# A change to a kernel

A Trainium2 kernel in raw Bass. Each change is traced through the code before it is run; then its result is given, and at the end why.

## The inputs

From the reference program:

~~~python
kernel_name = 'mk_adaln_d1_jaxref_r4_93bb07'
~~~

The reference program's inputs, by name, type and shape:

~~~text
L0_attn_x: float32 [4, 1024, 256]
L0_attn_Wq: float32 [256, 256]
L0_attn_Wk: float32 [256, 256]
L0_attn_Wv: float32 [256, 256]
L0_attn_Wo: float32 [256, 256]
L0_ffn_gate_w: float32 [16, 256]
L0_ffn_w_gate: float32 [16, 256, 128]
L0_ffn_w_up: float32 [16, 256, 128]
L0_ffn_w_down: float32 [16, 128, 256]
L0_ffn_ws_gate: float32 [256, 128]
L0_ffn_ws_up: float32 [256, 128]
L0_ffn_ws_down: float32 [128, 256]
L0_c: float32 [4, 256]
L0_wmod: float32 [256, 1536]
~~~

## The kernel

This version passes the check below. Parts that the changes do not touch are left out, as marked.

~~~python
from contextlib import ExitStack
import concourse.bass as bass
from concourse import mybir
ALU = mybir.AluOpType
ACT = mybir.ActivationFunctionType
AX = mybir.AxisListType
F32 = mybir.dt.float32
BF16 = mybir.dt.bfloat16
I32 = mybir.dt.int32
U32 = mybir.dt.uint32
ds = bass.ds
SP, PE = mybir.EngineType.SP, mybir.EngineType.PE
P = 128
MASKED = -1e30
EPS = 1e-5
SATURATED = 16.6355
UNROLL = 4
SPARE = 2 * UNROLL
def bass_adaln_attention_moe(nc, x, wq, wk, wv, wo, gate_w, w_gate, w_up, w_down, ws_gate, ws_up,
                             ws_down, cond, w_mod, out):
    B, T, D = x.shape
    NE, _, M = w_gate.shape
    H, SINKS, WINDOW = 16, 4, 128
    DH = D // H
    SCALE = DH ** -0.5
    TOPK, ROUTE_SCALE = 2, 2.5
    C = D // P
    CH = H // C
    HG = H // 4
    TPB = T // P
    TILES = B * TPB
    GROUP = 4
    GPB = TPB // GROUP
    CAP = B * T // P + 1
    MAX_TILES = (B * T * TOPK - NE) // P + NE
    MAX_TILES += -MAX_TILES % UNROLL
    MIN_TILES = B * T * TOPK // P
    TABLE = MAX_TILES + UNROLL
    ROWS = (NE * CAP + SPARE) * P
    NB = B * SINKS
    DA = DH + 1
    DX = D + 2
    PAD = 2.0 ** 20
    NR = NE + 2 * M
    assert WINDOW == P and D == 2 * P and M == P and H * SINKS == 64
    with ExitStack() as ctx:
        def sb(name, shape, dt=F32):
            return ctx.enter_context(nc.sbuf_tensor(name, shape, dt))
        def sem(name):
            return ctx.enter_context(nc.semaphore(name))
        slots = nc.dram_tensor("slots", (ROWS, DX), F32, kind="Internal").ap()
        ys = nc.dram_tensor("ys", (TOPK * B * T + TABLE * P, D), F32, kind="Internal").ap()
        mod_rows_out = nc.dram_tensor("mod_rows_out", (B, 4 * D), F32, kind="Internal").ap()
        bank = [ctx.enter_context(nc.psum_tensor(f"bank{i}", [P, 512], F32)) for i in range(8)]
        ident = sb("ident", [P, P])
        ident_b = sb("ident_b", [P, P], BF16)
        before_b = sb("before_b", [P, P], BF16)
        ones_b = sb("ones_b", [P, P], BF16)
        causal_b = sb("causal_b", [P, P], BF16)
        small_mask_b = sb("small_mask_b", [NB, B * H * SINKS], BF16)
# ... lines 61 to 94 left out
        GA, SB_, CB, GB = range(4)
        NORMED = slice(0, 2), slice(2, TPB - 1), slice(TPB - 1, TPB)
# ... lines 97 to 99 left out
        def norm_no(b, n):
            return norms.index(f"{n}{b}") + 1
        PT_BANK = 6, 6, 4, 6, 5
# ... lines 103 to 145 left out
        sg = sb("sg", [P, UNROLL, M])
        act_sb = sb("act_sb", [P, UNROLL, M])
        act_t = sb("act_t", [P, UNROLL, P])
        logit = sb("logit", [P, TPB, NE])
        top_v = sb("top_v", [P, TPB, 8])
        top_i = sb("top_i", [P, TPB, 8], U32)
        top_if = sb("top_if", [P, GROUP, TOPK])
        hot = sb("hot", [P, TOPK, GROUP, NE])
        mask_b = sb("mask_b", [P, GROUP, NE], BF16)
        mask_sum = sb("mask_sum", [P, NE])
        counted_b = sb("counted_b", [P, 2, NE], BF16)
        place = sb("place", [P, GROUP, NE])
        at_place = sb("at_place", [P, TOPK, GROUP, NE])
        slot_f = sb("slot_f", [P, TOPK, GROUP])
        slot_i = sb("slot_i", [P, TOPK, TPB], I32)
        val_all = sb("val_all", [P, TOPK, TILES])
        e_neg = sb("e_neg", [P, TOPK * TILES])
        score = sb("score", [P, TOPK, TILES])
        total = sb("total", [P, TILES])
        w_tok = sb("w_tok", [P, TOPK * TILES])
        steps_no = sb("steps_no", [P, TABLE])
        row_no = sb("row_no", [P, CAP - 1])
        n_e = sb("n_e", [P, NE])
        over = sb("over", [P, NE, CAP - 1])
        nt_e = sb("nt_e", [P, NE])
        ones_row = sb("ones_row", [P, NE])
        end_e = sb("end_e", [P, NE])
        tile_e = sb("tile_e", [P, TABLE])
        jump = sb("jump", [1, NE])
        past = wmod_flat[:, 0:TABLE * NE].rearrange("p (t e) -> p t e", e=NE)
        past_jump = wmod_flat[0:1, TABLE * NE:2 * TABLE * NE].rearrange("p (t e) -> p t e", e=NE)
        past_rows = sb("past_rows", [1, TABLE])
        n_over = sb("n_over", [1, MAX_TILES // UNROLL])
        n_fours = sb("n_fours", [1, 1])
        tab = sb("tab", [1, 2 * TABLE], I32)
        misc = sb("misc", [1, NE + 1], I32)
        xt = p_flat[:, 0:UNROLL * DX].rearrange("p (k d) -> p k d", d=DX)
        pt_flat = pt_win[:].rearrange("p h n -> p (h n)")
        y_sb = pt_flat[:, 0:UNROLL * D].rearrange("p (k d) -> p k d", d=D)
        row_f = sb("row_f", [P, UNROLL])
        row_all = sb("row_all", [P, TABLE], I32)
        row_i = sb("row_i", [P, UNROLL], I32)
        QUAD = 4
        RING = NE * C * 2 * M // (QUAD * TOPK * D)
        got = w_gu[:].rearrange("p (t n d) -> p t n d", n=TOPK, d=D)
        names = """
        ld_cond ld_wmod ld_small ld_wqk ld_wv ld_ws ld_exp x_small pad_dmas
        const setup_t cond_ready mod_ps mod_rows mod_ready col_ps
        col_ready mod_out mod_in sm_gate_ps sm_gate_sb
        sm_veps sm_rs sm_xnr sm_chain sm_hr sm_proj sm_vps sm_kqr sm_vr sm_log sm_sub sm_exp sm_ptp sm_ptr
        sm_ops sm_or sm_otp sm_otr sm_out sm_done
        at_ch at_xn at_xnt at_h at_q at_k at_v at_qs at_ks at_vs at_log at_sub
        at_exp at_pt at_pts at_o at_on at_ot at_ots at_out at_x
        ln_ch ln_veps ln_rstd h_cent h_ready wsd_ready
        tr_ps tr_sb gu_ps tanh_ready act_ch act_ready aps_ready act_t_sb y_ps y_added lg_ready top_ch rt_ch masks rank_ps
        rank_read slots_ready
        cnt_ps tb tables row_copied waited_apart e_ready part_ready both_ready gated_ready out_ready saved
        """.split()
        S = {n: sem(n) for n in names}
        ld_x = [sem(f"ld_x{b}") for b in range(B)]
        (xt_in, ex_tr_ps, ex_ht, ex_gu_ps, ex_silu, ex_act_sb, ex_at_ps, ex_at_sb, ex_y_ps, ex_y_sb, row_ready,
         y_out, got_in) = [
            [sem(f"{n}{k}") for k in range(UNROLL)] for n in """
            xt_in ex_tr_ps ex_ht ex_gu_ps ex_silu ex_act_sb ex_at_ps ex_at_sb ex_y_ps ex_y_sb row_ready
            y_out got_in""".split()]
        scattered = [sem(f"scattered{j}") for j in range(0, TPB, 2)]
        def xcols(t):
            return xs[:, ds(t * D, D)]
        def mbc(b, kind, n=1):
            return mod_bc[:, ds(b * (4 * D) + kind * D, n * D)]
        class Chain:
            def __init__(self, eng, s, i=0, per=0, at=0):
                self.eng, self.s, self.i, self.per, self.n = eng, s, i, per, at
            def done(self, ins, alone=False):
                ins.then_inc(self.s, 1)
                self.n += 1
                wait = wait_apart if alone else type(self.eng).wait_ge
                wait(self.eng, self.s, self.i * self.per + self.n)
        def wait_apart(eng, s, value):
            eng.wait_ge(s, value)
            if not isinstance(value, int):
                eng.sem_inc(S["waited_apart"], 1)
        def pad_experts(eng, engine, first):
            rows = nc.values_load_multi_w_load_instructions(
                misc[0:1, first:first + NE // 2], (engine,), min_val=0, max_val=ROWS - P,
                skip_runtime_bounds_check_because="a count of at most all tokens, on its expert's first row")[1]
            for row in rows:
                eng.dma_start(slots[ds(row, P), :], pads[:]).then_inc(S["pad_dmas"], 16)
        def tile_count(eng):
            last4 = eng.value_load(misc[0:1, NE:NE + 1], min_val=MIN_TILES // UNROLL - 1,
                                   max_val=MAX_TILES // UNROLL - 1)
            return last4, eng.snap(last4 + 1)
        def table(engine, first, n, top):
            return nc.values_load_multi_w_load_instructions(
                tab[0:1, ds(first, n)], (engine,), min_val=0, max_val=top,
                skip_runtime_bounds_check_because="the experts' numbers and tiles are clamped where the table is made")[1]
# ... lines 242 to 292 left out
            def load(row, k):
                sp.dma_start(xt[:, k, :], slots[ds(row, P), :]).then_inc(xt_in[k], 16)
# ... lines 295 to 306 left out
            def load_rows(q):
                at = q % RING * QUAD
                sp.dma_start(got[:, at:at + QUAD, :, :],
                             ys[q * QUAD * TOPK * P:(q + 1) * QUAD * TOPK * P, :]
                             .rearrange("(t p n) d -> p t n d", t=QUAD, n=TOPK)).then_inc(got_in[q % RING], 16)
# ... lines 312 to 323 left out
        def _(pool):
# ... lines 325 to 357 left out
            c.done(pool.affine_select(out=before_b[:], in_=before_b[:], pattern=[[-1, P]], compare_op=ALU.is_ge,
                                      fill=1.0, base=0, channel_multiplier=1))
            c.done(pool.memset(ones_b[:], 1.0))
            c.done(pool.memset(v_aug[:], 1.0))
            c.done(pool.memset(counted_b[:], 0.0))
            c.done(pool.memset(pads[:], 0.0))
            c.done(pool.memset(pads[:, D:D + 1], PAD))
            c.done(pool.iota(token2[:], pattern=[[2 * P, TILES]], base=0, channel_multiplier=2,
                             allow_small_or_imprecise_dtypes=True))
            c.done(pool.iota(pad_row[:], pattern=[[P, TABLE]], base=TOPK * B * T, channel_multiplier=1,
                             allow_small_or_imprecise_dtypes=True))
            c.done(pool.memset(ones_row[:], 1.0))
            c.done(pool.iota(expert_no[:], pattern=[[1, NE]], base=0, channel_multiplier=0,
                             allow_small_or_imprecise_dtypes=True))
            c.done(pool.iota(expert_row[:], pattern=[[CAP * P, NE]], base=0, channel_multiplier=0,
                             allow_small_or_imprecise_dtypes=True))
            c.done(pool.iota(steps_no[:], pattern=[[1, TABLE]], base=0, channel_multiplier=0,
                             allow_small_or_imprecise_dtypes=True))
            c.done(pool.iota(row_no[:], pattern=[[P, CAP - 1]], base=0, channel_multiplier=0,
                             allow_small_or_imprecise_dtypes=True))
            assert c.n == N_CONST
            def rsqrt(b, n, r):
                pool.wait_ge(S["ln_veps"], norm_no(b, n))
                pool.tensor_tensor(rstd[:, r], veps[:, r], minus_half[:, r], ALU.pow).then_inc(S["ln_rstd"], 1)
            def scatter(j):
                for k in range(TOPK):
                    pool.indirect_dma_start(
                        out=slots, out_offset=bass.IndirectOffsetOnAxis(ap=slot_i[:, k, j:j + 1], axis=0),
                        in_=h_sb[:, j, :], in_offset=None).then_inc(scattered[j // 2], 16)
            def norms_ahead(b):
                pool.wait_ge(S["ln_veps"], norm_no(b, "a"))
                pool.tensor_tensor(at_rs[:, 1:2], at_rs[:, 0:1], minus_half[:, 0:1], ALU.pow)\
                    .then_inc(S["ln_rstd"], 1)
                rsqrt(b, 0, NORMED[0])
# ... lines 392 to 394 left out
            for b in range(B):
                rsqrt(b, 1, NORMED[1])
                if b > 0:
                    pool.wait_ge(S["slots_ready"], b * GPB)
                    scatter(GROUP)
                    scatter(GROUP + 1)
                    pool.wait_ge(S["y_ps"], b * TPB)
                pool.tensor_tensor(wsd_gated[:], wsd_sb[:], mbc(b, GB), ALU.mult).then_inc(S["wsd_ready"], 1)
                if b > 0:
                    scatter(GROUP + 2)
                    scatter(GROUP + 3)
                pool.wait_ge(S["slots_ready"], b * GPB + 1)
                scatter(0)
                if b + 1 < B:
# ... lines 409 to 412 left out
                scatter(3)
            pool.wait_ge(S["slots_ready"], B * GPB)
            for j in range(GROUP, TPB):
                scatter(j)
            pool.wait_ge(S["tables"], 2)
            last4, fours = tile_count(pool)
            def put(t, k, u, n):
                wait_apart(pool, row_ready[k], n * 2)
                if u is not None:
                    wait_apart(pool, y_out[k], u * 16)
                pool.tensor_copy(row_i[:, k:k + 1], row_all[:, ds(t, 1)]).then_inc(S["row_copied"], 1)
                wait_apart(pool, ex_y_sb[k], n)
                wait_apart(pool, S["row_copied"], t + 1)
                pool.indirect_dma_start(out=ys, out_offset=bass.IndirectOffsetOnAxis(ap=row_i[:, k:k + 1], axis=0),
                                        in_=y_sb[:, k, :], in_offset=None).then_inc(y_out[k], 16)
# ... lines 428 to 438 left out
        def _(act):
# ... lines 440 to 444 left out
            act.wait_ge(S["ld_cond"], 16)
            act.activation(cond_act[:], cond_in[:], ACT.Silu).then_inc(S["cond_ready"], 1)
            act.wait_ge(S["setup_t"], 1)
            copy(cond_t[:].rearrange("p c b -> p (c b)"), bank[0][:, 0:C * B]).then_inc(S["cond_ready"], 1)
# ... lines 449 to 457 left out
            def tanh(b, j):
                act.wait_ge(S["gu_ps"], b * TPB + j)
                act.activation(sg[:, (j - 1) % UNROLL, :], bank[1][:, NE:NE + M], ACT.Tanh, scale=0.5)\
                    .then_inc(S["tanh_ready"], 1)
            def act_copy(b, j):
                act.wait_ge(S["aps_ready"], b * TPB + j - 1)
                copy(act_t[:, (j - 2) % UNROLL, :], bank[2][:, 0:P]).then_inc(S["act_t_sb"], 1)
            def h_copy(b, j):
                act.wait_ge(S["tr_ps"], b * TPB + j + 1)
                copy(ht[:, j % UNROLL, :, :].rearrange("p c n -> p (c n)"), bank[0][:, 0:D]).then_inc(S["tr_sb"], 1)
            def at_exp(b, g):
                act.wait_ge(S["at_sub"], b * (HG + 1) + g + 1)
                if g == HG:
                    act.activation(p_sink[:], p_sink[:], ACT.Exp, scale=SCALE).then_inc(S["at_exp"], 1)
                    return
                for i in range(4):
                    h = 4 * g + i
                    last = act.activation(p_win[:, h, :], bank[4 + g % 2][:, i * P:(i + 1) * P], ACT.Exp, scale=SCALE,
                                          bias=less_max[:, h:h + 1])
                last.then_inc(S["at_exp"], 1)
            def at_probs(b, g):
                act.wait_ge(S["at_pt"], b * (HG + 1) + g + 1)
                if g < HG:
                    copy(pt_win[:, 4 * g:4 * g + 4, :].rearrange("p h n -> p (h n)"), bank[PT_BANK[g]][:])\
                        .then_inc(S["at_pts"], 1)
                else:
                    copy(pt_sink[:], bank[PT_BANK[g]][0:H * SINKS, 0:P]).then_inc(S["at_pts"], 1)
            def second_keys(b, heads):
                for i in heads:
                    last = act.activation(kt_bd[:, 1, i, :], bank[4][:, 2 * P:3 * P], ACT.Copy,
                                          scale=own_rows[:, i:i + 1])
                if i == CH - 1:
                    last.then_inc(S["at_qs"], 1)
# ... lines 491 to 498 left out
                    elif j == 2:
                        at_probs(b, 0)
                    elif j == 3:
                        at_probs(b, 1)
                    elif j == 4:
                        at_probs(b, 3)
                        at_probs(b, 4)
                    elif j == 5:
                        act.wait_ge(S["at_ot"], b + 1)
                        copy(o_t[:].rearrange("p c n -> p (c n)"), bank[6][:, 0:D]).then_inc(S["at_ots"], 1)
                    if b or j >= 2:
                        act_copy(b, j)
                    h_copy(b, j)
                    if j == 0:
                        second_keys(b, range(3, CH))
                        act.wait_ge(S["at_v"], b + 1)
                        copy(v_aug[:, :, 0:DH], bank[6][:, 0:D].rearrange("p (h s) -> p h s", s=DH))\
                            .then_inc(S["at_vs"], 1)
                    elif j == 1:
                        at_exp(b, 0)
                    elif j == 2:
                        at_exp(b, 1)
                        at_exp(b, 2)
                    elif j == 3:
                        at_exp(b, 3)
                        at_exp(b, 4)
                        at_probs(b, 2)
            tanh(B, 0)
            act_copy(B, 0)
            act_copy(B, 1)
            act.wait_ge(S["tables"], 1)
            pad_experts(act, mybir.EngineType.Activation, NE // 2)
            act.activation(e_neg[:], val_all[:].rearrange("p k t -> p (k t)"), ACT.Exp, scale=-1.0)\
                .then_inc(S["e_ready"], 1)
            act.wait_ge(S["tables"], 2)
            last4, fours = tile_count(act)
            def ex_h(k, n):
                act.wait_ge(ex_tr_ps[k], n)
                copy(ht[:, k, :, :].rearrange("p c n -> p (c n)"), bank[k % 2][:, 0:D]).then_inc(ex_ht[k], 1)
            def ex_s(k, n):
                act.wait_ge(ex_gu_ps[k], n)
                act.activation(sg[:, k, :], bank[2 + k % 2][:, 0:M], ACT.Silu).then_inc(ex_silu[k], 1)
            ex_h(0, 1)
            for k in range(UNROLL):
                ex_h((k + 1) % UNROLL, 1 if k < UNROLL - 1 else 2)
                ex_s(k, 1)
            with act.Fori(1, fours) as u:
                n = act.snap(u + 1)
                for k in range(UNROLL - 1):
                    ex_h(k + 1, n)
                    ex_s(k, n)
                ex_h(0, n + 1)
                ex_s(UNROLL - 1, n)
            for t in range(TILES):
                q, k = t // QUAD, t % (RING * QUAD)
                act.wait_ge(got_in[q % RING], 16 * (q // RING + 1))
                act.activation(got[:, k, 0, :], got[:, k, 0, :], ACT.Copy, scale=w_tok[:, t:t + 1])\
                    .then_inc(S["part_ready"], 1)
        @block.tensor
        def _(pe):
            mm = nc.tensor.matmul
            def transpose(o, i):
                n = i.shape[0]
                return nc.tensor.transpose(o, i, ident[0:n, 0:n])
            def at_tr(b):
                pe.wait_ge(S["at_xn"], b + 1)
                for k in range(C):
                    last = transpose(bank[7][:, k * P:(k + 1) * P], at_xn_sb[:, k * P:(k + 1) * P])
                last.then_inc(S["at_xnt"], 1)
# ... lines 568 to 574 left out
            for s in range(2 * C):
                for k in range(C):
                    last = mm(bank[2][:, s * B:(s + 1) * B], wmod_sb[:, k, s * P:(s + 1) * P], cond_t[:, k, :],
                              start=(k == 0), stop=(k == C - 1))
            last.then_inc(S["col_ps"], 1)
# ... lines 580 to 583 left out
            for n in (1, 2):
                for k in range(C):
                    last = mm(bank[4 + n][0:B, :], cond_t[:, k, :], wmod_sb[:, k, n * 2 * D:(n + 1) * 2 * D],
                              start=(k == 0), stop=(k == C - 1))
            last.then_inc(S["mod_ps"], 1)
# ... lines 589 to 593 left out
            for n, w in enumerate((wk_sb, wq_sb)):
                for c in range(C):
                    o = (n * C + c) * NB
                    for k in range(C):
                        last = mm(bank[1][:, o:o + NB], w[:, k, c * P:(c + 1) * P],
                                  sm_h[:, k, n, :, :].rearrange("p b i -> p (b i)"), start=(k == 0),
                                  stop=(k == C - 1))
# ... lines 601 to 603 left out
            for b in range(B):
                for k in range(C):
                    last = mm(bank[2 + b // 2][0:H * SINKS, (b % 2) * D:(b % 2 + 1) * D],
                              sm_hrep[:, (k * B + b) * H * SINKS:(k * B + b + 1) * H * SINKS], wv_sb[:, k, :],
                              start=(k == 0), stop=(k == C - 1))
            last.then_inc(S["sm_vps"], 1)
            pe.wait_ge(S["mod_ready"], 1)
            pe.wait_ge(S["const"], N_CONST)
            mm(bank[6][0:NB, 0:D], pick_rows[:], mod[:, 2 * D:3 * D], start=True, stop=True)\
                .then_inc(S["sm_gate_ps"], 1)
            pe.wait_ge(S["sm_kqr"], 1 + C)
            logits = bank[4][0:NB, 0:B * H * SINKS].rearrange("q (b h k) -> q b h k", b=B, h=H)
            mm(bank[4][0:NB, 0:B * H * SINKS], ident_b[0:NB, 0:NB], small_mask_b[:], start=True, stop=False,
               skip_group_check=True)
            for c in range(C):
                last = mm(logits.rearrange("q b (c i) k -> q c i b k", c=C)[:, c], sm_q_t[:, c, :],
                          sink_kt[:, c, :, :].rearrange("p i (b k) -> p i b k", b=B), start=False,
                          stop=(c == C - 1), skip_group_check=True)
            last.then_inc(S["sm_log"], 1)
            pe.wait_ge(S["sm_exp"], 1)
# ... lines 624 to 630 left out
            for b in range(B):
                last = mm(bank[6][0:NB, 0:H * DA], sm_pt[:, b, :], sink_v[:, b * H * DA:(b + 1) * H * DA],
                          start=(b == 0), stop=(b == B - 1))
            last.then_inc(S["sm_ops"], 1)
# ... lines 635 to 641 left out
            for k in range(C):
                last = mm(bank[7][0:NB, 0:D], sm_ot[:, k, :], wo_sb[:, k, :], start=(k == 0), stop=(k == C - 1))
            last.then_inc(S["sm_out"], 1)
            pe.wait_ge(S["ld_ws"], 48)
            def at_qkv(b):
                pe.wait_ge(S["at_h"], b * C + C)
                for w, c, o, s in ((wk_sb, 0, bank[5][:, 0:P], "at_k"), (wq_sb, 0, bank[4][:, 0:P], None),
                                   (wq_sb, 1, bank[4][:, P:2 * P], None), (wk_sb, 1, bank[4][:, 2 * P:3 * P], "at_q")):
                    for k in range(C):
                        last = mm(o, w[:, k, c * P:(c + 1) * P], at_ht[:, k, :], start=(k == 0), stop=(k == C - 1))
                    if s:
                        last.then_inc(S[s], 1)
                for k in range(C):
                    last = mm(bank[6][:, 0:D], at_ht[:, k, :], wv_sb[:, k, :], start=(k == 0), stop=(k == C - 1))
                last.then_inc(S["at_v"], 1)
            def at_sinks(b):
                pe.wait_ge(S["at_qs"], b * 2 + 1)
                for c in range(C):
                    last = mm(bank[7][:, c * CH * SINKS:(c + 1) * CH * SINKS], qt[:, c, :],
                              sink_kt[:, c, :, ds(b * SINKS, SINKS)], start=True, stop=True)
                last.then_inc(S["at_log"], 1)
            def at_logits(b, g):
                o = bank[4 + g % 2][:]
                if g >= 2:
                    pe.wait_ge(S["at_exp"], b * (HG + 1) + g - 1)
                if g == 0:
                    pe.wait_ge(S["at_ks"], b + 1)
                    pe.wait_ge(S["at_qs"], b * 2 + 2)
                mm(o, ident_b[:], causal_b[:].unsqueeze(1).to_broadcast([P, 4, P]), start=True, stop=False,
                   skip_group_check=True)
                c, i = divmod(4 * g, CH)
                mm(o, qt[:, c, :], kt_bd[:, c, i:i + 4, :].rearrange("p i n -> p (i n)"), start=False, stop=True,
                   skip_group_check=True).then_inc(S["at_log"], 1)
            def at_probs_t(b, g):
                (wait_apart if g == HG else type(pe).wait_ge)(pe, S["at_exp"], b * (HG + 1) + g + 1)
                if g in (1, 3):
                    pe.wait_ge(S["at_pts"], b * (HG + 1) + (g + 1) // 2)
                if g == HG:
                    transpose(bank[PT_BANK[g]][0:H * SINKS, 0:P], p_sink[:].rearrange("q h k -> q (h k)"))\
                        .then_inc(S["at_pt"], 1)
                    return
                for i in range(4):
                    last = transpose(bank[PT_BANK[g]][:, i * P:(i + 1) * P], p_win[:, 4 * g + i, :])
                last.then_inc(S["at_pt"], 1)
            def at_values(b):
                wait_apart(pe, S["at_pts"], b * (HG + 1) + HG + 1)
                mm(bank[7][:, 0:H * DA], pt_sink[:], sink_v[:, ds(b * (H * DA), H * DA)], start=True, stop=False,
                   skip_group_check=True)
                for h in range(H):
                    last = mm(bank[7][:, h * DA:(h + 1) * DA], pt_win[:, h, :], v_aug[:, h, :], start=False,
                              stop=(h == H - 1), skip_group_check=True)
                last.then_inc(S["at_o"], 1)
            def at_out_t(b):
                pe.wait_ge(S["at_on"], b + 1)
                for k in range(C):
                    last = transpose(bank[6][:, k * P:(k + 1) * P],
                                     o_n[:].rearrange("q h s -> q (h s)")[:, k * P:(k + 1) * P])
                last.then_inc(S["at_ot"], 1)
            def at_project(b):
                pe.wait_ge(S["at_ots"], b + 1)
                for k in range(C):
                    last = mm(bank[5][:, 0:D], o_t[:, k, :], wo_sb[:, k, :], start=(k == 0), stop=(k == C - 1))
                last.then_inc(S["at_out"], 1)
            def tr(b, j):
                pe.wait_ge(S["h_ready"], b * TPB + j + 1)
                for k in range(C):
                    last = transpose(bank[0][:, k * P:(k + 1) * P], h_sb[:, j, k * P:(k + 1) * P])
                last.then_inc(S["tr_ps"], 1)
            def gate_up(b, j, first=False):
                pe.wait_ge(S["tr_sb"], b * TPB + j)
                if not first or j >= 2:
                    pe.wait_ge(S["act_ready"], b * TPB + j - 1)
                    pe.wait_ge(S["lg_ready"], b * TPB + j - 1)
                for k in range(C):
                    last = mm(bank[1][:, 0:NR], ht[:, (j - 1) % UNROLL, k, :], w_route[:, k, :],
                              start=(k == 0), stop=(k == C - 1))
                last.then_inc(S["gu_ps"], 1)
            def act_tr(b, j, first=False):
                pe.wait_ge(S["act_ready"], b * TPB + j - 1)
                if not first or j >= 3:
                    pe.wait_ge(S["act_t_sb"], b * TPB + j - 2)
                transpose(bank[2][:, 0:P], act_sb[:, (j - 2) % UNROLL, :]).then_inc(S["aps_ready"], 1)
            def down(b, j, first=False):
                pe.wait_ge(S["act_t_sb"], b * TPB + j - 2)
                if j == 3:
                    pe.wait_ge(S["wsd_ready"], b + 1)
                if not first or j >= 4:
                    pe.wait_ge(S["y_added"], b * TPB + j - 3)
                if j == 2 or j == GROUP + 2:
                    pe.wait_ge(S["rank_read"], b * GPB + j // GROUP)
                mm(bank[3][:, 0:D], act_t[:, (j - 3) % UNROLL, :], wsd_gated[:], start=True, stop=True)\
                    .then_inc(S["y_ps"], 1)
            def rank(b, j):
                g = 1 if j == 1 else 0
                pe.wait_ge(S["masks"], b * GPB + 1 - g)
                pe.wait_ge(S["y_added"], b * TPB + j - 3)
                o = bank[3][:, D:D + GROUP * NE]
                mm(o, ones_b[:], counted_b[:, g, :].unsqueeze(1).to_broadcast([P, GROUP, NE]), start=True,
                   stop=False, skip_group_check=True)
                last = mm(o, before_b[:], mask_b[:].rearrange("p t e -> p (t e)"), start=False, stop=False,
                          skip_group_check=True)
                for i in range(GROUP - 1):
                    last = mm(bank[3][:, D + (i + 1) * NE:D + GROUP * NE], ones_b[:],
                              mask_b[:, i:i + 1, :].to_broadcast([P, GROUP - 1 - i, NE]), start=False,
                              stop=(i == GROUP - 2), skip_group_check=True)
                last.then_inc(S["rank_ps"], 1)
            for b in range(B):
# ... lines 749 to 757 left out
                        at_logits(b, 1)
                    elif j == 2:
                        at_logits(b, 2)
                        pe.wait_ge(S["at_vs"], b + 1)
                        at_probs_t(b, 0)
                    elif j == 3:
                        at_logits(b, 3)
                        at_probs_t(b, 1)
                    elif j == 4:
                        at_probs_t(b, 3)
                        at_probs_t(b, 4)
                    elif j == 5:
                        at_out_t(b)
                    if before or j >= 2:
                        act_tr(b, j, b == 0)
                    if (before and j == 1) or j == GROUP + 1:
                        rank(b, j)
                    if j == 5:
                        at_project(b)
                    elif j == TPB - 1 and b + 1 < B:
                        at_tr(b + 1)
                    tr(b, j)
                    if before or j >= 3:
                        down(b, j, b == 0)
                    if j == 3:
                        at_probs_t(b, 2)
                    elif j == 4:
                        at_values(b)
            gate_up(B, 0)
            act_tr(B, 0)
            down(B, 0)
            act_tr(B, 1)
            rank(B, 1)
            down(B, 1)
            down(B, 2)
            pe.wait_ge(S["rank_read"], B * GPB)
            pe.wait_ge(S["rt_ch"], RT_CH * GPB * B)
            mm(bank[0][:, 0:NE], ones_b[:], counted_b[:, 0, :], start=True, stop=True).then_inc(S["cnt_ps"], 1)
            pe.wait_ge(S["tables"], 2)
            pe.wait_ge(S["ld_exp"], 16 * (2 * C + 1))
            last4, fours = tile_count(pe)
            def ex_tr(k, n):
                pe.wait_ge(xt_in[k], n * 16)
                for c in range(C):
                    last = transpose(bank[k % 2][:, c * P:(c + 1) * P], xt[:, k, c * P:(c + 1) * P])
                last.then_inc(ex_tr_ps[k], 1)
            def ex_gu(k, e, n):
                pe.wait_ge(ex_ht[k], n)
                for c in range(C):
                    last = mm(bank[2 + k % 2][:, 0:2 * M], ht[:, k, c, :], w_gu[:, ds(e + c * NE * 2 * M, 2 * M)],
                              start=(c == 0), stop=(c == C - 1))
                last.then_inc(ex_gu_ps[k], 1)
            def ex_at(k, n):
                pe.wait_ge(ex_act_sb[k], n)
                transpose(bank[4 + k % 2][:, 0:P], act_sb[:, k, :]).then_inc(ex_at_ps[k], 1)
            def ex_dn(k, e, n):
                pe.wait_ge(ex_at_sb[k], n)
                mm(bank[6 + k % 2][:, 0:D], act_t[:, k, :], w_dn[:, ds(e, D)], start=True, stop=True)\
                    .then_inc(ex_y_ps[k], 1)
            e = table(PE, 0, UNROLL, (NE - 1) * 2 * M)
            ex_tr(0, 1)
            for k in range(UNROLL):
                ex_tr((k + 1) % UNROLL, 1 if k < UNROLL - 1 else 2)
                ex_gu(k, e[k], 1)
                if k >= 1:
                    ex_at(k - 1, 1)
                if k >= 2:
                    ex_dn(k - 2, e[k - 2], 1)
            with pe.Fori(1, fours) as u:
                e = table(PE, u * UNROLL - 2, UNROLL + 2, (NE - 1) * 2 * M)
                n = pe.snap(u + 1)
                for k in range(UNROLL):
# ... lines 830 to 838 left out
        def _(dve):
# ... lines 840 to 842 left out
            def at_norm(b, at):
                at.done(v.bn_stats(at_stats[:], xcols(b * TPB + TPB - 1)), alone=True)
                at.done(v.bn_aggr(at_mv[:], at_stats[:]))
                v.tensor_scalar(at_rs[:, 0:1], at_mv[:, 1:2], EPS, None, ALU.add).then_inc(S["ln_veps"], 1)
            def at_xn(b):
                dve.wait_ge(S["ln_rstd"], norm_no(b, "a"))
                v.tensor_scalar(at_xn_sb[:], xcols(b * TPB + TPB - 1), at_mv[:, 0:1], at_rs[:, 1:2], ALU.subtract,
                                ALU.mult).then_inc(S["at_xn"], 1)
            def at_modulate(b):
                dve.wait_ge(S["at_xnt"], b + 1)
                for k in range(C):
                    v.tensor_scalar(at_ht[:, k, :], bank[7][:, k * P:(k + 1) * P],
                                    mod_col[:, ds(b + (C + k) * B, 1)], mod_col[:, ds(b + k * B, 1)],
                                    ALU.mult, ALU.add).then_inc(S["at_h"], 1)
            def at_keys(b):
                dve.wait_ge(S["at_k"], b + 1)
                v.tensor_tensor(kt_bd[:, 0, :, :], bank[5][:, 0:P].unsqueeze(1).to_broadcast([P, CH, P]),
                                own_rows[:].unsqueeze(2).to_broadcast([P, CH, P]), ALU.mult).then_inc(S["at_ks"], 1)
            def at_sink_max(b, at):
                dve.wait_ge(S["at_log"], b * (HG + 1) + 1)
                at.done(v.tensor_reduce(m_sink[:], ls, AX.X, ALU.max))
            def at_less_max(b, g, at):
                dve.wait_ge(S["at_log"], b * (HG + 1) + g + 2)
                hs = slice(4 * g, 4 * g + 4)
                at.done(v.tensor_reduce(m_win[:, hs], lws[g], AX.X, ALU.max))
                at.done(v.tensor_tensor(m_all[:, hs], m_win[:, hs], m_sink[:, hs], ALU.max))
                v.tensor_scalar(less_max[:, hs], m_all[:, hs], -SCALE, None, ALU.mult).then_inc(S["at_sub"], 1)
            def at_sinks_less_max(b):
                v.tensor_tensor(p_sink[:], ls, m_all[:].unsqueeze(2).to_broadcast([P, H, SINKS]), ALU.subtract)\
                    .then_inc(S["at_sub"], 1)
            def at_normalise(b, at):
                dve.wait_ge(S["at_o"], b + 1)
                ob = bank[7][:, 0:H * DA].rearrange("q (h s) -> q h s", h=H)
                at.done(v.reciprocal(rden[:], ob[:, :, DH]))
                v.tensor_tensor(o_n[:], ob[:, :, 0:DH], rden[:].unsqueeze(2).to_broadcast([P, H, DH]), ALU.mult)\
                    .then_inc(S["at_on"], 1)
            def at_add(b, at):
                dve.wait_ge(S["at_out"], b + 1)
                at.done(v.tensor_tensor(o_g[:], bank[5][:, 0:D], mbc(b, GA), ALU.mult))
                tail = xcols(b * TPB + TPB - 1)
                v.tensor_tensor(tail, tail, o_g[:], ALU.add).then_inc(S["at_x"], 1)
# ... lines 884 to 895 left out
            def h_tile(b, j, first):
                dve.wait_ge(S["ln_rstd"], norm_no(b, 0 if j < 2 else 1 if j < TPB - 1 else 2))
                v.scalar_tensor_tensor(centred[:, j % 2, :], xcols(b * TPB + j), mv[:, j, 0:1], mbc(b, CB),
                                       ALU.subtract, ALU.mult).then_inc(S["h_cent"], 1)
                if not first:
                    dve.wait_ge(scattered[j // 2], b * (2 * 16 * TOPK))
                wait_apart(dve, S["h_cent"], b * TPB + j + 1)
                v.scalar_tensor_tensor(h_sb[:, j, 0:D], centred[:, j % 2, :], rstd[:, j:j + 1], mbc(b, SB_),
                                       ALU.mult, ALU.add).then_inc(S["h_ready"], 1)
            def activation(b, j):
                k = (j - 1) % TPB
                dve.wait_ge(S["tanh_ready"], b * TPB + j)
                v.scalar_tensor_tensor(act_sb[:, k % UNROLL, :], sg[:, k % UNROLL, :], 1.0, bank[1][:, NE + M:NR],
                                       ALU.add, ALU.mult).then_inc(S["act_ch"], 1)
                v.tensor_scalar(logit[:, k, :], bank[1][:, 0:NE], SATURATED, None, ALU.min)\
                    .then_inc(S["lg_ready"], 1)
                wait_apart(dve, S["act_ch"], b * TPB + j)
                v.scalar_tensor_tensor(act_sb[:, k % UNROLL, :], bank[1][:, NE:NE + M], 0.5,
                                       act_sb[:, k % UNROLL, :], ALU.mult, ALU.mult).then_inc(S["act_ready"], 1)
                wait_apart(dve, S["lg_ready"], b * TPB + j)
                v.max(top_v[:, k, :], logit[:, k, :]).then_inc(S["top_ch"], 1)
                wait_apart(dve, S["top_ch"], b * (2 * TPB) + 2 * j - 1)
                v.max_index(top_i[:, k, :], top_v[:, k, :], logit[:, k, :]).then_inc(S["top_ch"], 1)
            def add_y(b, j):
                dve.wait_ge(S["y_ps"], b * TPB + j - 2)
                x = xcols(b * TPB + j - 3)
                v.tensor_tensor(x, x, bank[3][:, 0:D], ALU.add).then_inc(S["y_added"], 1)
            def chosen(b, j):
                first = b * TPB + j - GROUP
                g = 1 if j == 0 else 0
                r = slice(g * GROUP, (g + 1) * GROUP)
                rt = Chain(dve, S["rt_ch"], b, GPB * RT_CH, -g * RT_CH)
                dve.wait_ge(S["top_ch"], b * (2 * TPB) + 2 * j)
                v.tensor_copy(val_all[:, :, ds(first, GROUP)], top_v[:, r, 0:TOPK].rearrange("p t k -> p k t"))\
                    .then_inc(S["rt_ch"], 1)
                rt.n += 1
                rt.done(v.tensor_copy(top_if[:], top_i[:, r, 0:TOPK]))
                for n in range(TOPK):
                    rt.done(v.tensor_tensor(hot[:, n, :, :], expert_no[:].unsqueeze(1).to_broadcast([P, GROUP, NE]),
                                            top_if[:, :, n:n + 1].to_broadcast([P, GROUP, NE]), ALU.is_equal))
                for col, src in ((D, token2[:, ds(first, GROUP)]), (D + 1, top_if[:, :, 0])):
                    v.tensor_copy(h_sb[:, r, col], src).then_inc(S["rt_ch"], 1)
                    rt.n += 1
                v.tensor_tensor(mask_b[:], hot[:, 0, :, :], hot[:, 1, :, :], ALU.add).then_inc(S["masks"], 1)
                dve.wait_ge(S["masks"], b * GPB + 1 - g)
                rt.done(v.tensor_reduce(mask_sum[:], mask_b[:].rearrange("p t e -> p e t"), AX.X, ALU.add))
                return rt
            def placed(b, j, rt):
                g = 1 if j == 1 else 0
                dve.wait_ge(S["rank_ps"], b * GPB + 1 - g)
                wait_apart(dve, S["y_ps"], b * TPB + j - 2)
                v.tensor_tensor(place[:], bank[3][:, D:D + GROUP * NE].rearrange("p (t e) -> p t e", e=NE),
                                expert_row[:].unsqueeze(1).to_broadcast([P, GROUP, NE]), ALU.add)\
                    .then_inc(S["rank_read"], 1)
                rt.done(v.tensor_tensor(counted_b[:, 1 - g, :], counted_b[:, g, :], mask_sum[:], ALU.add))
                dve.wait_ge(S["rank_read"], b * GPB + 1 - g)
                for n in range(TOPK):
                    rt.done(v.tensor_tensor(at_place[:, n, :, :], place[:], hot[:, n, :, :], ALU.mult))
                rt.done(v.tensor_reduce(slot_f[:], at_place[:], AX.X, ALU.add))
                r = slice(g * GROUP, (g + 1) * GROUP)
                v.tensor_copy(slot_i[:, :, r], slot_f[:]).then_inc(S["slots_ready"], 1)
            dve.wait_ge(S["ld_small"], 48 * B)
            ch = Chain(dve, S["sm_chain"])
            ch.done(v.bn_stats(sm_stats[:], sm_in))
            ch.done(v.bn_aggr(sm_mv[:], sm_stats[:]))
            v.tensor_scalar(sm_rstd[:, 0:1], sm_mv[:, 1:2], EPS, None, ALU.add).then_inc(S["sm_veps"], 1)
            dve.wait_ge(S["sm_rs"], 1)
            v.tensor_scalar(sm_xn, sm_in, sm_mv[:, 0:1], sm_rstd[:, 1:2], ALU.subtract, ALU.mult)\
                .then_inc(S["sm_xnr"], 1)
            dve.wait_ge(S["col_ps"], 1)
            v.tensor_copy(mod_col[:, 0:C * B], bank[2][:, 0:C * B]).then_inc(S["col_ready"], 1)
            v.tensor_scalar(mod_col[:, C * B:2 * C * B], bank[2][:, C * B:2 * C * B], 1.0, None, ALU.add)\
                .then_inc(S["col_ready"], 1)
            dve.wait_ge(S["col_ready"], 2)
            dve.wait_ge(S["setup_t"], 2)
            for k in range(C):
                view = bank[0][:, k * 2 * NB:(k + 1) * 2 * NB].rearrange("p (n b i) -> p n b i", n=2, b=B)
                for b in range(B):
                    v.tensor_scalar(sm_h[:, k, :, b, :], view[:, :, b, :],
                                    mod_col[:, (C + k) * B + b:(C + k) * B + b + 1],
                                    mod_col[:, k * B + b:k * B + b + 1], ALU.mult, ALU.add).then_inc(S["sm_hr"], 1)
            dve.wait_ge(S["sm_hr"], C * B)
            for k in range(C):
                rep = sm_hrep[:, k * B * H * SINKS:(k + 1) * B * H * SINKS]
                v.tensor_copy(rep.rearrange("p (b h i) -> p b h i", b=B, h=H),
                              sm_h[:, k, 0, :, :].unsqueeze(2).to_broadcast([P, B, H, SINKS]))\
                    .then_inc(S["sm_hr"], 1)
            dve.wait_ge(S["mod_ps"], 1)
            for n in (1, 2):
# ... lines 985 to 1042 left out
            for b in range(B):
                first = b == 0
                h_tile(b, 0, first)
                if not first:
                    add_y(b - 1, 7)
                    activation(b, 0)
                at_keys(b)
                if not first:
                    rt = chosen(b, 0)
                h_tile(b, 1, first)
                if not first:
                    add_y(b, 0)
                else:
                    dve.wait_ge(S["x_small"], 16 * B)
# ... lines 1057 to 1061 left out
                if not first:
                    placed(b, 1, rt)
                    add_y(b, 1)
                at_less_max(b, 1, at)
                activation(b, 2)
                at_less_max(b, 2, at)
                h_tile(b, 3, first)
                if not first:
                    add_y(b, 2)
                activation(b, 3)
                at_less_max(b, 3, at)
                at_sinks_less_max(b)
                h_tile(b, 4, first)
                add_y(b, 3)
                activation(b, 4)
                rt = chosen(b, 4)
                h_tile(b, 5, first)
                add_y(b, 4)
                at_normalise(b, at)
                activation(b, 5)
                h_tile(b, 6, first)
                at_add(b, at)
                placed(b, 5, rt)
                add_y(b, 5)
                activation(b, 6)
                if b + 1 < B:
                    dve.wait_ge(ld_x[b + 1], 16)
                    at_norm(b + 1, at)
                    norm_stats(b + 1, 0, ln)
                dve.wait_ge(S["at_x"], b + 1)
                norm_stats(b, 2, ln)
                if b + 1 < B:
                    at_xn(b + 1)
                h_tile(b, 7, first)
                add_y(b, 6)
                if b + 1 < B:
                    at_modulate(b + 1)
                activation(b, 7)
                if b + 1 < B:
                    norm_stats(b + 1, 1, ln)
            add_y(B - 1, 7)
            activation(B, 0)
            add_y(B, 0)
            rt = chosen(B, 0)
            placed(B, 1, rt)
            add_y(B, 1)
            add_y(B, 2)
            dve.wait_ge(S["cnt_ps"], 1)
            dve.wait_ge(S["slots_ready"], B * GPB)
            tb = Chain(dve, S["tb"])
            tb.done(v.tensor_copy(n_e[:], bank[0][:, 0:NE]))
            v.tensor_tensor(misc[:, 0:NE], n_e[0:1, :], expert_row[0:1, :], ALU.add).then_inc(S["tables"], 1)
            tb.done(v.tensor_tensor(over[:], n_e[:].unsqueeze(2).to_broadcast([P, NE, CAP - 1]),
                                    row_no[:].unsqueeze(1).to_broadcast([P, NE, CAP - 1]), ALU.is_gt))
            tb.done(v.tensor_reduce(nt_e[:], over[:], AX.X, ALU.add))
            tb.done(v.tensor_tensor_scan(end_e[:], ones_row[:], nt_e[:], 0.0, ALU.mult, ALU.add))
            tb.done(v.tensor_scalar(jump[:], nt_e[0:1, :], -float(P), float(CAP * P), ALU.mult, ALU.add))
            tb.done(v.tensor_tensor(past, steps_no[:].unsqueeze(2).to_broadcast([P, TABLE, NE]),
                                    end_e[:].unsqueeze(1).to_broadcast([P, TABLE, NE]), ALU.is_ge))
            tb.done(v.tensor_tensor(past_jump, past[0:1, :, :], jump[:].unsqueeze(1).to_broadcast([1, TABLE, NE]),
                                    ALU.mult))
            tb.done(v.tensor_reduce(past_rows[:], past_jump, AX.X, ALU.add))
            tb.done(v.tensor_reduce(tile_e[:], past, AX.X, ALU.add))
            tb.done(v.tensor_tensor(n_over[:], end_e[0:1, NE - 1:NE].to_broadcast([1, MAX_TILES // UNROLL]),
                                    steps_no[0:1, 0:MAX_TILES:UNROLL], ALU.is_gt))
            tb.done(v.tensor_scalar(tile_e[:], tile_e[:], float(NE - 1), None, ALU.min))
            tb.done(v.tensor_reduce(n_fours[:], n_over[:], AX.X, ALU.add))
            tb.done(v.tensor_scalar(tab[:, 0:TABLE], tile_e[0:1, :], float(2 * M), None, ALU.mult))
            tb.done(v.scalar_tensor_tensor(tab[:, TABLE:2 * TABLE], steps_no[0:1, :], float(P), past_rows[:], ALU.mult,
                                           ALU.add))
            v.tensor_scalar(misc[:, NE:NE + 1], n_fours[:], -1.0, None, ALU.add).then_inc(S["tables"], 1)
            dve.wait_ge(S["e_ready"], 1)
            sc = score[:].rearrange("p k t -> p (k t)")
            tb.done(v.tensor_scalar(e_neg[:], e_neg[:], 1.0, None, ALU.add))
            tb.done(v.reciprocal(sc, e_neg[:]))
            tb.done(v.tensor_tensor(total[:], score[:, 0, :], score[:, 1, :], ALU.add))
            tb.done(v.tensor_scalar(total[:], total[:], 1e-20, None, ALU.add))
            tb.done(v.reciprocal(total[:], total[:]))
            for n in range(TOPK):
                tb.done(v.scalar_tensor_tensor(w_tok[:, n * TILES:(n + 1) * TILES], score[:, n, :], ROUTE_SCALE,
                                              total[:], ALU.mult, ALU.mult))
            dve.wait_ge(S["tables"], 2)
            last4, fours = tile_count(dve)
            def ex_act(k, n):
                dve.wait_ge(ex_silu[k], n)
                v.tensor_tensor(act_sb[:, k, :], bank[2 + k % 2][:, M:2 * M], sg[:, k, :], ALU.mult)\
                    .then_inc(ex_act_sb[k], 1)
            def ex_at(k, n):
                dve.wait_ge(ex_at_ps[k], n)
                v.tensor_copy(act_t[:, k, :], bank[4 + k % 2][:, 0:P]).then_inc(ex_at_sb[k], 1)
            def ex_y(k, n, stored):
                dve.wait_ge(ex_y_ps[k], n)
                if stored is not None:
                    dve.wait_ge(y_out[k], stored * 16)
                v.tensor_copy(y_sb[:, k, :], bank[6 + k % 2][:, 0:D]).then_inc(ex_y_sb[k], 1)
            def rows(t, k, n):
                dve.wait_ge(xt_in[k], n * 16)
                v.scalar_tensor_tensor(row_f[:, k:k + 1], xt[:, k, D + 1:DX], tile_e[:, ds(t, 1)],
                                       xt[:, k, D:D + 1], ALU.not_equal, ALU.add).then_inc(row_ready[k], 1)
                wait_apart(dve, row_ready[k], n * 2 - 1)
                v.tensor_tensor(row_all[:, ds(t, 1)], row_f[:, k:k + 1], pad_row[:, ds(t, 1)], ALU.min)\
                    .then_inc(row_ready[k], 1)
            for t in range(2 * UNROLL):
                k, n = t % UNROLL, t // UNROLL + 1
                rows(t, k, n)
                ex_act(k, n)
                if t >= 1:
                    ex_at((t - 1) % UNROLL, (t - 1) // UNROLL + 1)
                if t >= 2:
                    ex_y((t - 2) % UNROLL, (t - 2) // UNROLL + 1, 1 if t - 2 >= UNROLL else None)
            with dve.Fori(2, fours) as u:
                n = dve.snap(u + 1)
                for k in range(UNROLL):
                    rows(u * UNROLL + k, k, n)
                    ex_act(k, n)
                    ex_at((k - 1) % UNROLL, n if k >= 1 else u)
                    ex_y((k - 2) % UNROLL, n if k >= 2 else u, u if k >= 2 else u - 1)
            ex_at(UNROLL - 1, fours)
            ex_y(UNROLL - 2, fours, last4)
            ex_y(UNROLL - 1, fours, last4)
            for t in range(TILES):
                k = t % (RING * QUAD)
                dve.wait_ge(S["part_ready"], t + 1)
                v.scalar_tensor_tensor(got[:, k, 1, :], got[:, k, 1, :], w_tok[:, t + TILES:t + TILES + 1],
                                       got[:, k, 0, :], ALU.mult, ALU.add).then_inc(S["both_ready"], 1)
                dve.wait_ge(S["both_ready"], t + 1)
                v.tensor_tensor(got[:, k, 0, :], got[:, k, 1, :], mbc(t // TPB, GB), ALU.mult)\
                    .then_inc(S["gated_ready"], 1)
N_CONST = 31
RT_CH = 11
_INS = ["L0_attn_x", "L0_attn_Wq", "L0_attn_Wk", "L0_attn_Wv", "L0_attn_Wo", "L0_ffn_gate_w", "L0_ffn_w_gate",
        "L0_ffn_w_up", "L0_ffn_w_down", "L0_ffn_ws_gate", "L0_ffn_ws_up", "L0_ffn_ws_down", "L0_c", "L0_wmod"]
_OUTS = [((4, 1024, 256), "float32")]
def kernel(**inputs):
    import numpy as _np
    import concourse.bacc as _bacc
    from concourse import mybir as _mybir
    from concourse.bass_utils import run_bass_kernel_spmd as _run
    nc = _bacc.Bacc("TRN2", target_bir_lowering=False, num_devices=1)
    arrays, args = {}, []
    for name in _INS:
        a = _np.ascontiguousarray(inputs[name])
        arrays[f"in_{name}_dram"] = a
        args.append(nc.dram_tensor(f"in_{name}_dram", a.shape, _mybir.dt.from_np(a.dtype), kind="ExternalInput").ap())
    for i, (shape, dtype) in enumerate(_OUTS):
        dt = _mybir.dt.from_np(_np.dtype(dtype))
        args.append(nc.dram_tensor(f"out_{i}_dram", shape, dt, kind="ExternalOutput").ap())
    bass_adaln_attention_moe(nc, *args)
    r = _run(nc, [arrays], core_ids=[0])
    got = tuple(r.results[0][f"out_{i}_dram"] for i in range(len(_OUTS)))
    return got[0]
~~~

## The check

Each version is built for the chip and then run in the instruction-level simulator with its race detector on. The run must end, and the outputs must be finite and agree with the reference within bounds. A version can fail by a data race, a semaphore race, a deadlock, NaN or inf, wrong values, a read of memory that it has not written, or a refusal by the build. The simulator fills memory that was never written with NaN and refuses most reads of bytes that still belong to an earlier tile.

## Change 1, to the kernel above

~~~diff
--- before.py
+++ after.py
@@ -177,6 +177,7 @@
         past_rows = sb("past_rows", [1, TABLE])
         n_over = sb("n_over", [1, MAX_TILES // UNROLL])
         n_fours = sb("n_fours", [1, 1])
+        silu_first = sb("silu_first", [1, 1])
         tab = sb("tab", [1, 2 * TABLE], I32)
         misc = sb("misc", [1, NE + 1], I32)
         xt = p_flat[:, 0:UNROLL * DX].rearrange("p (k d) -> p k d", d=DX)
@@ -530,6 +531,7 @@
             pad_experts(act, mybir.EngineType.Activation, NE // 2)
             act.activation(e_neg[:], val_all[:].rearrange("p k t -> p (k t)"), ACT.Exp, scale=-1.0)\
                 .then_inc(S["e_ready"], 1)
+            act.activation(silu_first[:], ones_row[0:1, 0:1], ACT.Silu)
             act.wait_ge(S["tables"], 2)
             last4, fours = tile_count(act)
             def ex_h(k, n):
@@ -789,10 +791,9 @@
             act_tr(B, 1)
             rank(B, 1)
             down(B, 1)
+            pe.wait_ge(S["rt_ch"], RT_CH * GPB * B - AFTER_COUNTED)
+            mm(bank[0][:, 0:NE], ones_b[:], counted_b[:, 0, :], start=True, stop=True).then_inc(S["cnt_ps"], 1)
             down(B, 2)
-            pe.wait_ge(S["rank_read"], B * GPB)
-            pe.wait_ge(S["rt_ch"], RT_CH * GPB * B)
-            mm(bank[0][:, 0:NE], ones_b[:], counted_b[:, 0, :], start=True, stop=True).then_inc(S["cnt_ps"], 1)
             pe.wait_ge(S["tables"], 2)
             pe.wait_ge(S["ld_exp"], 16 * (2 * C + 1))
             last4, fours = tile_count(pe)
@@ -942,12 +943,12 @@
                 return rt
             def placed(b, j, rt):
                 g = 1 if j == 1 else 0
+                rt.done(v.tensor_tensor(counted_b[:, 1 - g, :], counted_b[:, g, :], mask_sum[:], ALU.add))
                 dve.wait_ge(S["rank_ps"], b * GPB + 1 - g)
                 wait_apart(dve, S["y_ps"], b * TPB + j - 2)
                 v.tensor_tensor(place[:], bank[3][:, D:D + GROUP * NE].rearrange("p (t e) -> p t e", e=NE),
                                 expert_row[:].unsqueeze(1).to_broadcast([P, GROUP, NE]), ALU.add)\
                     .then_inc(S["rank_read"], 1)
-                rt.done(v.tensor_tensor(counted_b[:, 1 - g, :], counted_b[:, g, :], mask_sum[:], ALU.add))
                 dve.wait_ge(S["rank_read"], b * GPB + 1 - g)
                 for n in range(TOPK):
                     rt.done(v.tensor_tensor(at_place[:, n, :, :], place[:], hot[:, n, :, :], ALU.mult))
@@ -1104,13 +1105,12 @@
             add_y(B, 0)
             rt = chosen(B, 0)
             placed(B, 1, rt)
-            add_y(B, 1)
-            add_y(B, 2)
             dve.wait_ge(S["cnt_ps"], 1)
             dve.wait_ge(S["slots_ready"], B * GPB)
             tb = Chain(dve, S["tb"])
             tb.done(v.tensor_copy(n_e[:], bank[0][:, 0:NE]))
             v.tensor_tensor(misc[:, 0:NE], n_e[0:1, :], expert_row[0:1, :], ALU.add).then_inc(S["tables"], 1)
+            add_y(B, 1)
             tb.done(v.tensor_tensor(over[:], n_e[:].unsqueeze(2).to_broadcast([P, NE, CAP - 1]),
                                     row_no[:].unsqueeze(1).to_broadcast([P, NE, CAP - 1]), ALU.is_gt))
             tb.done(v.tensor_reduce(nt_e[:], over[:], AX.X, ALU.add))
@@ -1129,6 +1129,7 @@
             tb.done(v.tensor_scalar(tab[:, 0:TABLE], tile_e[0:1, :], float(2 * M), None, ALU.mult))
             tb.done(v.scalar_tensor_tensor(tab[:, TABLE:2 * TABLE], steps_no[0:1, :], float(P), past_rows[:], ALU.mult,
                                            ALU.add))
+            add_y(B, 2)
             v.tensor_scalar(misc[:, NE:NE + 1], n_fours[:], -1.0, None, ALU.add).then_inc(S["tables"], 1)
             dve.wait_ge(S["e_ready"], 1)
             sc = score[:].rearrange("p k t -> p (k t)")
@@ -1189,6 +1190,7 @@
                     .then_inc(S["gated_ready"], 1)
 N_CONST = 31
 RT_CH = 11
+AFTER_COUNTED = 3
 _INS = ["L0_attn_x", "L0_attn_Wq", "L0_attn_Wk", "L0_attn_Wv", "L0_attn_Wo", "L0_ffn_gate_w", "L0_ffn_w_gate",
         "L0_ffn_w_up", "L0_ffn_w_down", "L0_ffn_ws_gate", "L0_ffn_ws_up", "L0_ffn_ws_down", "L0_c", "L0_wmod"]
 _OUTS = [((4, 1024, 256), "float32")]
~~~

### Trace

1. The hunks, in order.
 - New SBUF tensor `silu_first` [1,1] F32.
 - ACT gains a Silu on `ones_row[0:1,0:1]`, after the `e_neg` Exp.
 - PE: the count matmul (bank 0, `counted_b[:,0]`, `cnt_ps`) moves between `down(B,1)` and `down(B,2)`. The waits `rank_read` >= B*GPB and `rt_ch` >= RT_CH*GPB*B go; one on `rt_ch` minus AFTER_COUNTED comes.
 - `placed`: the `counted_b` add moves ahead of the `rank_ps` and `y_ps` waits.
 - DVE tail: `add_y(B,1)` moves behind the first `tables` increment, `add_y(B,2)` ahead of the second.
 - AFTER_COUNTED = 3.

2. Does `silu_first` read written bytes? `ones_row` is memset by Pool under that name, before `expert_row` in the Pool chain. ACT has passed `tables` >= 1, whose producer reads `expert_row` on DVE; any const wait covering that read covers the earlier memset. DVE's own const wait is in lines left out. Both operands are SBUF, partition 0, fp32, and Silu is already used. Nothing reads the result. The neighbouring Exp keeps its own `e_ready`. Growth is tiny; the space total cannot be formed.

3. Is 3 the right constant? Increments of `rt_ch` per group: `val_all` 1, `top_if` 2, `hot` 3 and 4, the two columns 5 and 6, `mask_sum` 7, `counted_b` 8, `at_place` 9 and 10, `slot_f` 11. With B=4 and GPB=2 the total is 88, so the wait is 85. The last group starts at 4*22-11 = 77, and its eighth is 85. Increment 85 is issued only after DVE waited for 84, and 86 only after 85. Only DVE increments it, so 85 means exactly that `counted_b` landed.

4. Could the earlier `counted_b` write hit a matmul still reading it? For `placed(0,5)`, g=0: it writes half 1, while `rank(0,5)` reads half 0. For `placed(b,1)`, g=1: it writes half 0, and the concurrent rank reads half 1. The rank that last read the half being written was waited for through `rank_ps` in the preceding `placed`. At the end `placed(4,1)` writes half 0, which the count matmul reads. `mask_sum` was awaited in `chosen`. The first read needs the zero memset; `chosen` has already used `expert_no`, initialised later in the Pool chain. The position in the chain stays eighth, so wait values in the middle (b*22+8, b*22-3) remain consistent.

5. Bank 0: is it free at the new place? Its last transpose is number 32, copied by ACT with `tr_sb` 32; `gate_up(B,0)` waited for `tr_sb` >= 32. The next writer is `ex_tr(0,1)`, behind `tables` >= 2, after DVE copied `n_e`. start=True clears only bank 0's bits.

6. Which protection went with `rank_read` >= 8? `place` reads bank 3. `down(B,2)` itself has `if j == 2`, which waits `rank_read` >= 4*2+0 = 8. `down(B,1)` precedes `place`, since `placed` waits `y_ps` >= 31. The removed 88 wait leaves PE's later work behind `tables` 2, and DVE reaches that after `slots_ready` 8.

7. Does the new order cycle? PE: `rank(B,1)` and `down(B,1)` need `y_added` 30, from `add_y(B,0)`, before `chosen`. The matmul needs 85, which DVE now produces without PE. DVE then gets `rank_ps` 8, `y_ps` 31, `cnt_ps` 1, posts `tables` 1 and runs `add_y(B,1)`, giving `y_added` 31. `down(B,2)` needs `y_added` 31, `rank_read` 8 and `act_t_sb` 32; ACT posts that in `act_copy(B,1)` before any `tables` wait. It yields `y_ps` 32 for `add_y(B,2)`, ahead of `tables` 2. PE reaches its `tables` 2 wait only afterwards. The chain runs out without a cycle.

8. Is bank 3 reused before `add_y(B,2)` has read it? `ex_gu(1)` writes it behind `tables` 2, incremented by the next DVE instruction. The Trainium skill gives DVE a strict FIFO, with the next operation not starting until the pipe empties, so that completion covers the read. `add_y` touches only `xs` and bank 3; the tb operands and semaphore stay disjoint. The final use of `xs` lies in omitted lines, but both adds still precede every `gated_ready`.

9. The arithmetic is unchanged. The riskiest new access is the count matmul's read of `counted_b[:,0]`, closed by `rt_ch` >= 85; next is `down(B,2)` into bank 3, closed by its own `rank_read` wait. No fault found; a clean run is the forecast, with residual doubt over hidden const waits.

Verdict before the run: it passes the check (chance of passing: 90 in 100).

### Result

The version passed the check.

## Why change 1 passed

A near version failed with a data race:

~~~text
PsumBankConflict: PSUM bank conflict (core 0): PE WRITE(bank3) and the earlier DVE READ(bank3) both use PSUM bank 3, partitions 0-31, and nothing orders them: the earlier instruction is DVE instruction #601 and engine PE is only synchronized with DVE instructions through #600.
Prior Instruction I-3689 : DVE TensorTensor wait:S[y_ps]>=32 out=[dt.float32@xs_set+7936:[[8192, 128], [1, 256]]] in=[dt.float32@xs_set+7936:[[8192, 128], [1, 256]], dt.float32@bank3_set:[[512, 128], [1, 256]]] op=AluOpType.add  update:S[y_added]++1
[cut]
~~~

From that version to this one:

~~~diff
--- before.py
+++ after.py
@@ -1130,6 +1130,6 @@
             tb.done(v.scalar_tensor_tensor(tab[:, TABLE:2 * TABLE], steps_no[0:1, :], float(P), past_rows[:], ALU.mult,
                                            ALU.add))
+            add_y(B, 2)
             v.tensor_scalar(misc[:, NE:NE + 1], n_fours[:], -1.0, None, ALU.add).then_inc(S["tables"], 1)
-            add_y(B, 2)
             dve.wait_ge(S["e_ready"], 1)
             sc = score[:].rearrange("p k t -> p (k t)")
~~~

The easiest place to break is bank 3. `add_y(B, 2)` used to run well before `tables` reached 2. It now stands directly before the `misc[:, NE:NE + 1]` instruction that makes the second `tables` increment.

PE passes `pe.wait_ge(S["tables"], 2)` and later writes bank 3 in `ex_gu`, where `bank[2 + k % 2]` with k = 1 is bank 3. No PE wait on `y_added` 32 is printed, so `tables` >= 2 is what orders that write after the DVE read. It does so only because the add comes before the increment.

The near version had the two lines the other way round. Its message names the add: DVE TensorTensor, `wait:S[y_ps]>=32`, reading `bank3_set`, instruction #601, with PE synchronized only through #600. #600 is likely the `misc` instruction. The PE write is not named in the cut message and is likely `ex_gu` with k = 1. That an increment covers its own instruction and earlier DVE ones, and not a later one, comes from the message.

The moved `down(B, 2)` is safe against the read of `place`: its own `if j == 2` branch waits for `rank_read` >= 8. The moves close no cycle: it needs `y_added` 31, from `add_y(B, 1)`, which DVE issues after `cnt_ps` 1, and that comes from the count matmul, which PE now issues before `down(B, 2)` and whose `rt_ch` 85 DVE produces before it waits for `rank_ps` 8.

The trace in hindsight. The forecast was right. Step 8 decided it: it named the bank, the later writer and the line order that the near version breaks. Steps 6 and 7 recount correctly: `rank_read` 8, `y_ps` 31 then 32, `y_added` 30 then 31.

One support in step 8 is false for this pair: "the next operation not starting until the pipe empties". The Trainium skill's VectorE page says an instruction that is not held starts earlier. Here the SBUF inputs and outputs of both instructions start in quadrant 0, so by its model the `misc` instruction is not held. What remains is the strict FIFO, which the skill's PSUM page states, and the order the simulator accepts; the chip was not run.

The pass settles, for the simulator, the doubt about left-out const waits. The store of `xs` is also left out.

To carry over. When a PSUM read is moved near an increment that lets another engine reuse its bank, check that the read stands before that increment in the reading engine's order, and that whatever relied on a removed wait is still ordered without it.
